# A change to a kernel

A Trainium2 kernel in raw Bass. Each change is traced through the code before it is run; then its result is given, and at the end why.

## The inputs

From the reference program:

~~~python
kernel_name = 'mk_perceiver_d1_seqx_r4_73dd31'
~~~

The reference program's inputs, by name, type and shape:

~~~text
x: float32 [1, 128, 512]
ctx_2048: float32 [1, 12544, 512]
mask_BxS2_ff1: float32 [1, 12544]
L0_xattn_Wq: float32 [512, 512]
L0_xattn_bq: float32 [512]
L0_xattn_Wk: float32 [512, 512]
L0_xattn_bk: float32 [512]
L0_xattn_Wv: float32 [512, 512]
L0_xattn_bv: float32 [512]
L0_xattn_Wqf: float32 [64, 32]
L0_xattn_Wkf: float32 [64, 32]
L0_xattn_Wo: float32 [512, 512]
L0_xattn_bo: float32 [512]
L0_attn_w_qkv: float32 [1536, 512]
L0_attn_w_swiglu: float32 [4096, 512]
L0_attn_w_out: float32 [512, 2048]
L0_ffn_w_router: float32 [2, 512]
L0_ffn_w_fc: float32 [2, 2048, 512]
L0_ffn_w_proj: float32 [2, 512, 2048]
~~~

## The kernel

This version passes the check below. Parts that the changes do not touch are left out, as marked.

~~~python
import concourse.bass as bass
from concourse import mybir
from contextlib import ExitStack
P = 128
D = 512
KC = D // P
NH = 16
HD = D // NH
FD = 64
NF = NH * FD
S_CTX = 12544
HALF = 256
CHUNK = 2 * HALF
TILES = CHUNK // P
NH_CTX = S_CTX // HALF
LAST = NH_CTX // 2
LAST_TILES = NH_CTX % 2 * (HALF // P)
NT = S_CTX // P
GRP = P // HD
GF = GRP * FD
NPAIR = NF // P
PAIR = 2 * HD
JOBS = 4
DFF = 2048
LN_EPS = 1e-5
RMS_EPS = 1.1920929e-07
DEN_EPS = 1e-8
CUM_EPS = 1e-6
SWI_HALF = KC * DFF
QKV_AT, SWI_AT = 0, KC * 3 * D
EARLY = SWI_AT + SWI_HALF
PIECE = 1024
NPIECE = EARLY // PIECE
STAGE = EARLY - 8 * PIECE
def perceiver_kernel(nc, x_in, ctx_in, mask_in, wq_in, bq_in, wk_in, bk_in, wv_in, bv_in, bdq_in, bdk_in,
                     bo_in, wo_in, early_in, swib_in, wout_in, wr_in, fc_in, proj_in, ident_in, tri_in, out):
    f32, f32r = mybir.dt.float32, mybir.dt.float32r
    ALU, ACT, AX = mybir.AluOpType, mybir.ActivationFunctionType, mybir.AxisListType
    ctx = ExitStack()
    with ctx:
        def sb(name, shape, dt=f32, where=ctx):
            return where.enter_context(nc.sbuf_tensor(name, shape, dt))
        def sem(name):
            return ctx.enter_context(nc.semaphore(name))
        early = sb("early", [P, EARLY])
        x_sb = sb("x_sb", [P, D])
        ident = sb("ident", [P, P])
# ... lines 48 to 50 left out
        ksum_acc = sb("ksum_acc", [P, NF])
# ... lines 52 to 61 left out
        wk_hi = sb("wk_hi", [P, KC, KC, P], f32r, phase)
        wk_lo = sb("wk_lo", [P, KC, KC, P], f32r, phase)
        ctx_raw = sb("ctx_raw", [P, KC, HALF], f32, phase)
        ctx_hi = sb("ctx_hi", [P, 2, KC, CHUNK], f32r, phase)
        ctx_lo = sb("ctx_lo", [P, 2, KC, CHUNK], f32r, phase)
        wv_hi = sb("wv_hi", [P, KC, D], f32r, phase)
# ... lines 68 to 101 left out
        fc1 = swi_b[:, :].rearrange("p (k n) -> p k n", k=KC)
        def staged(at, n):
            return early[:, STAGE + at:STAGE + at + n]
        wq = staged(0, KC * D).rearrange("p (k n) -> p k n", k=KC)
        wk_raw = staged(KC * D, KC * D).rearrange("p (m k n) -> p m k n", m=KC, k=KC)
        ctx_raw_b = early[:, 0:KC * HALF].rearrange("p (k t) -> p k t", k=KC)
        wv_raw = staged(2 * KC * D, KC * D).rearrange("p (k n) -> p k n", k=KC)
        z0 = staged(3 * KC * D, D)
        z0_T = staged(3 * KC * D + D, D).rearrange("p (k t) -> p k t", k=KC)
# ... lines 111 to 113 left out
        def bank(name):
            return ctx.enter_context(nc.psum_tensor(name, [P, 512], f32))
        k_bank = bank("k_bank")
        v_bank = bank("v_bank")
        f_ps = [bank("f_ps0"), bank("f_ps1")]
        kv_ps = ctx.enter_context(nc.psum_tensor("kv_ps", [P, NPAIR, 2, P], f32))
        kv_bank = [kv_ps[:, 2 * b:2 * b + 2, :, :].rearrange("p a b c -> p (a b c)") for b in range(4)]
        k_first = [k_bank, v_bank, kv_bank[2], kv_bank[3]]
        k_ps, v_ps = [k_bank[:, :], v_bank[:, :]], [kv_bank[1], kv_bank[2]]
        turn_ps = [kv_bank[3], f_ps[1]]
        o_ps = [v_bank[:, 0:D // 2], kv_bank[1][:, 0:D // 2]]
        half_ps = [kv_bank[0][:, 0:D // 2], kv_bank[3][:, 0:D // 2]]
        num_ps, den_ps = kv_bank[0], v_bank
        x_loaded = sem("x_loaded")
        ident_loaded = sem("ident_loaded")
        wk_loaded = [sem("wk_loaded0"), sem("wk_loaded1")]
        bdk_loaded = sem("bdk_loaded")
        bias_loaded = sem("bias_loaded")
        wq_loaded = sem("wq_loaded")
        wv_loaded = sem("wv_loaded")
        mask_loaded = sem("mask_loaded")
        ctx_loaded = sem("ctx_loaded")
        ctxb_loaded = sem("ctxb_loaded")
        early_loaded = sem("early_loaded")
        tail_small_loaded = sem("tail_small_loaded")
# ... lines 139 to 151 left out
        rms_ready = sem("rms_ready")
        wk_hi_ready = sem("wk_hi_ready")
        wk_lo_ready = sem("wk_lo_ready")
        bd_hi_ready = sem("bd_hi_ready")
        bd_lo_ready = sem("bd_lo_ready")
        wv_hi_ready = sem("wv_hi_ready")
        wv_lo_ready = sem("wv_lo_ready")
        z0_ready = sem("z0_ready")
        z0T_done = sem("z0T_done")
        z0T_ready = sem("z0T_ready")
        q_done = sem("q_done")
        q_ready = sem("q_ready")
        qf_done = sem("qf_done")
        qf_ready = sem("qf_ready")
        ctx_hi_ready = sem("ctx_hi_ready")
        ctx_lo_ready = sem("ctx_lo_ready")
        ctx0_lo_ready = sem("ctx0_lo_ready")
        k_done = sem("k_done")
        k_hi_ready = sem("k_hi_ready")
        k_lo_ready = sem("k_lo_ready")
        v_done = sem("v_done")
        v_hi_ready = sem("v_hi_ready")
        v_lo_ready = sem("v_lo_ready")
        f_done = sem("f_done")
        fb_ready = sem("fb_ready")
        fsum_ready = sem("fsum_ready")
# ... lines 178 to 206 left out
        hidT_done = sem("hidT_done")
        hidT_ready = sem("hidT_ready")
        down_done = sem("down_done")
        logit_done = sem("logit_done")
        logit_neg_ready = sem("logit_neg_ready")
        expl_ready = sem("expl_ready")
        fc_done = sem("fc_done")
        fc_half_ready = sem("fc_half_ready")
        out_ready = sem("out_ready")
        block = ctx.enter_context(nc.Block())
        @block.sync
        def _(sp):
            for b in range(2):
                ms = slice(2 * b, 2 * b + 2)
                sp.dma_start(wk_raw[:, ms, :, :], wk_in[:, ms, :, :]).then_inc(wk_loaded[b], 16)
                if b == 0:
                    sp.dma_start(ctx_raw[:, :, :], ctx_in[0, :, :, :]).then_inc(ctx_loaded, 16)
                    sp.dma_start(ctx_raw_b, ctx_in[1, :, :, :]).then_inc(ctxb_loaded, 16)
            sp.dma_start(wv_raw, wv_in).then_inc(wv_loaded, 16)
            sp.dma_start(x_sb[:, :], x_in).then_inc(x_loaded, 16)
            sp.dma_start(ident[:, :], ident_in).then_inc(ident_loaded, 16)
            sp.dma_start(wq, wq_in).then_inc(wq_loaded, 16)
            def load_half(h):
                sp.wait_ge(ctx_lo_ready, 2 * h - 2)
                sp.dma_start(ctx_raw[:, :, :], ctx_in[h, :, :, :]).then_inc(ctx_loaded, 16)
            sp.wait_ge(ctx0_lo_ready, 2)
            load_half(2)
            load_half(3)
            sp.wait_ge(wv_lo_ready, 2)
            sp.wait_ge(bd_lo_ready, 1)
            sp.wait_ge(qf_done, 2)
            with sp.Fori(4, 4 + NPIECE) as h:
                load_half(h)
                sp.dma_start(early[:, bass.ds((h - 4) * PIECE, PIECE)], early_in[h - 4, :, :])\
                  .then_inc(early_loaded, 16)
            with sp.Fori(4 + NPIECE, NH_CTX) as h:
                load_half(h)
            sp.wait_ge(k_done, KC * (LAST + 1))
            sp.dma_start(bv[:, :], bv_in).then_inc(tail_small_loaded, 16)
            sp.dma_start(bo[:, :], bo_in).then_inc(tail_small_loaded, 16)
            sp.dma_start(tri[:, :], tri_in).then_inc(tail_small_loaded, 16)
            sp.dma_start(w_router[:, :, :], wr_in).then_inc(tail_small_loaded, 16)
            sp.wait_ge(kv_done, NT + 1)
            sp.wait_ge(ksumT_done, 1)
            sp.dma_start(w_o[:, :, :], wo_in).then_inc(wo_loaded, 16)
            sp.dma_start(swi_b[:, :], swib_in).then_inc(swib_loaded, 16)
            sp.dma_start(w_out[:, :, :], wout_in).then_inc(wout_loaded, 16)
            sp.dma_start(fc0[:, :, :], fc_in[0, :, :, :]).then_inc(fc0_loaded, 16)
            sp.wait_ge(u_done, 2)
            sp.dma_start(proj0, proj_in[0, :, :, :]).then_inc(proj0_loaded, 16)
            sp.wait_ge(u_done, 4)
            sp.dma_start(fc1, fc_in[1, :, :, :]).then_inc(fc1_loaded, 16)
            sp.wait_ge(down_done, 2)
            sp.dma_start(w_out[:, :, :], proj_in[1, :, :, :]).then_inc(proj1_loaded, 16)
            for b in range(2):
                cols = slice(b * D // 2, (b + 1) * D // 2)
                sp.wait_ge(out_ready, b + 1)
                sp.dma_start(out[0, :, cols], hid[:, 0, cols]).then_inc(out_stored, 16)
            sp.wait_ge(out_stored, 32)
        @block.gpsimd
        def _(pool):
            pool.memset(half[:, :], -0.5).then_inc(consts_set, 1)
            pool.memset(ones[:, :], 1.0).then_inc(consts_set, 1)
            pool.memset(ksum_acc[:, :], 0.0).then_inc(consts_set, 1)
            def rstd(n, col, m):
                pool.wait_ge(var_ready, n)
                pool.tensor_tensor(stat[:, col:col + m], stat[:, col:col + m],
                                   half[:, 0:1].to_broadcast([P, m]), ALU.pow).then_inc(rstd_ready, 1)
            def split_ctx_low(g, s, t):
                pool.wait_ge(ctx_hi_ready, g - 1)
                cols = slice(t * P, (t + 1) * P)
                pool.tensor_tensor(ctx_lo[:, s, :, cols], ctx_raw[:, :, t % 2 * P:(t % 2 + 1) * P],
                                   ctx_hi[:, s, :, cols].bitcast(f32), ALU.subtract).then_inc(ctx_lo_ready, 1)
            def add_features(n, t, first=False):
                pool.wait_ge(kf_ready, n + 1)
                pool.wait_ge(consts_set, 3) if first else pool.wait_ge(ksum_added, n)
                pool.tensor_tensor(ksum_acc[:, :].rearrange("p (j f) -> p j f", f=P),
                                   ksum_acc[:, :].rearrange("p (j f) -> p j f", f=P), kf[:, t % 2, :, :], ALU.add)\
                    .then_inc(ksum_added, 1)
            def period(c, s, splits=TILES):
                n = TILES * c
                for t in range(TILES):
                    if t < splits:
                        split_ctx_low(n + 2 * TILES + t, s, t)
                    add_features(n + t, t)
            for b in range(2):
                pool.wait_ge(ctx_hi_ready, b + 1)
                cols = slice(b * HALF, (b + 1) * HALF)
                pool.tensor_tensor(ctx_lo[:, 0, KC - 1, cols], (ctx_raw, ctx_raw_b)[b][:, KC - 1, :],
                                   ctx_hi[:, 0, KC - 1, cols].bitcast(f32), ALU.subtract).then_inc(ctx_lo_ready, 1)
            pool.wait_ge(consts_set, 3)
            rstd(1, 8, 1)
            pool.wait_ge(wv_hi_ready, 1)
            pool.tensor_tensor(wv_lo[:, KC // 2:KC, :], wv_raw[:, KC // 2:KC, :],
                               wv_hi[:, KC // 2:KC, :].bitcast(f32), ALU.subtract).then_inc(wv_lo_ready, 1)
            for t in range(TILES):
                split_ctx_low(TILES + t, 1, t)
            for t in range(TILES):
                split_ctx_low(2 * TILES + t, 0, t)
                add_features(t, t, first=t == 0)
            with pool.Fori(1, LAST - 3, 2) as c:
                period(c, 1)
                period(c + 1, 0)
            period(LAST - 3, 1)
            period(LAST - 2, 0, splits=LAST_TILES)
            period(LAST - 1, 1, splits=0)
            pool.wait_ge(k_done, KC * (LAST + 1))
            pool.memset(kv_k[:, :, :], 0.0).then_inc(kv_zero, 1)
            pool.memset(ksum_k[:, :, :], 0.0).then_inc(kv_zero, 1)
            pool.wait_ge(tail_small_loaded, 16 * 4)
            pool.wait_ge(den_left, 1)
            pool.tensor_tensor(att[:, :].rearrange("p (h e) -> p h e", h=NH),
                               bv[:, :].rearrange("p (h e) -> p h e", h=NH),
                               den[:, :].unsqueeze(2).to_broadcast([P, NH, HD]), ALU.mult).then_inc(bv_den_ready, 1)
            rstd(2, 8, 2)
            for i in range(2):
                pool.wait_ge(squares_ready, i + 1)
                pool.tensor_tensor(stat[:, 10 + i:11 + i], stat[:, 10 + i:11 + i], rms_eps[:, :], ALU.add)\
                    .then_inc(square_eps, 1)
                pool.wait_ge(square_eps, i + 1)
                pool.tensor_tensor(stat[:, 10 + i:11 + i], stat[:, 10 + i:11 + i], half[:, 0:1], ALU.pow)\
                    .then_inc(rms_ready, 1)
            rstd(3, 8, 1)
        @block.scalar
        def _(act):
            act.wait_ge(consts_set, 1)
            act.activation(stat[:, 31:32], half[:, :], ACT.Copy)
            act.dma_start(bias_cols[:, 0:KC], bq_in).then_inc(bias_loaded, 16)
            act.dma_start(bias_cols[:, KC:2 * KC], bk_in).then_inc(bias_loaded, 16)
            act.dma_start(bdk, bdk_in).then_inc(bdk_loaded, 16)
            act.dma_start(bdq, bdq_in).then_inc(wq_loaded, 16)
            act.dma_start(mask[:, :], mask_in).then_inc(mask_loaded, 16)
            def split_ctx_high(h, s, t):
                act.wait_ge(ctx_loaded, 16 * h)
                act.activation(ctx_hi[:, s, :, t * P:(t + 1) * P], ctx_raw[:, :, t % 2 * P:(t % 2 + 1) * P], ACT.Copy)\
                   .then_inc(ctx_hi_ready, 1)
            def keys_high(c, s, m, src, n):
                act.wait_ge(k_done, KC * c + m + 1)
                for h in range(2):
                    rows = slice(PAIR * h, PAIR * (h + 1))
                    act.activation(keys_2[rows, s, 2 * m + h, 0:n], src[rows, 0:n], ACT.Identity,
                                   bias=bias_cols[rows, KC + m:KC + m + 1]).then_inc(k_hi_ready, 1)
            def values_high(n, t, first, bank=v_bank):
                act.wait_ge(v_done, n + 1)
                if not first:
                    act.wait_ge(kv_done, n - 1)
                act.activation(v_2[:, t % 2, :, 0, :], bank[:, :].rearrange("p (j e) -> p j e", e=PAIR),
                               ACT.Copy).then_inc(v_hi_ready, 1)
            def features_share(n, i, first):
                job = JOBS * n + i
                act.wait_ge(f_done, job + 1)
                if not (first and i < 2):
                    act.wait_ge(fsum_ready, job - 1)
                act.activation(fb[:, i % 2, :, :], f_ps[i % 2][:, :].rearrange("p (j x f) -> p j x f", j=2, x=2)
                               [:, :, 1, :], ACT.Copy).then_inc(fb_ready, 1)
            def features_high(n, t):
                act.wait_ge(kf_ready, n + 1)
                act.activation(kf_2[:, t % 2, :, 0, :], kf[:, t % 2, :, :], ACT.Copy).then_inc(kf_hi_ready, 1)
            def features_high_last(b):
                act.wait_ge(kf_ready, NT + b)
                js = slice(b * NPAIR // 2, (b + 1) * NPAIR // 2)
                act.activation(kf_2[:, 1, js, 0, :], kf[:, 1, js, :], ACT.Copy).then_inc(kf_hi_ready, 1)
            def tile(n, t, first=False, keys=(), splits=()):
                features_share(n, 0, first and t == 0)
                if not (first and t == 0):
                    features_high(n - 1, t - 1)
                features_share(n, 1, first and t == 0)
                values_high(n, t, first)
                for x in splits:
                    split_ctx_high(*x)
                features_share(n, 2, False)
                features_share(n, 3, False)
                for k in keys:
                    keys_high(*k)
            def tile_last(n, t):
                features_share(n, 0, False)
                features_high(n - 1, t - 1)
                for i in (1, 2):
                    features_share(n, i, False)
                values_high(n, t, False, k_bank if t else v_bank)
                features_share(n, 3, False)
            def period(c, s, splits=TILES, keys=CHUNK):
                n = TILES * c
                for t in range(TILES):
                    tile(n + t, t, keys=((c + 1, 1 - s, t, k_bank, keys),),
                         splits=((2 * c + 4 + t // 2, s, t),) if t < splits else ())
            def split_wk_high(b):
                ms = slice(2 * b, 2 * b + 2)
                act.wait_ge(wk_loaded[b], 16)
                act.activation(wk_hi[:, ms, :, :], wk_raw[:, ms, :, :], ACT.Copy).then_inc(wk_hi_ready, 1)
            split_wk_high(0)
            act.wait_ge(ctx_loaded, 16)
            act.activation(ctx_hi[:, 0, :, 0:HALF], ctx_raw[:, :, :], ACT.Copy).then_inc(ctx_hi_ready, 1)
            act.wait_ge(ctxb_loaded, 16)
            act.activation(ctx_hi[:, 0, :, HALF:CHUNK], ctx_raw_b, ACT.Copy).then_inc(ctx_hi_ready, 1)
            split_wk_high(1)
            act.wait_ge(bdk_loaded, 16)
            act.activation(bd[:, 0, :], bdk, ACT.Copy).then_inc(bd_hi_ready, 1)
            act.wait_ge(wv_loaded, 16)
            act.activation(wv_hi[:, :, :], wv_raw, ACT.Copy).then_inc(wv_hi_ready, 1)
            act.wait_ge(bias_loaded, 32)
            for m in range(KC):
                keys_high(0, 0, m, k_first[m], CHUNK)
                split_ctx_high(2 + m // 2, 1, m)
            for t in range(TILES):
                tile(t, t, first=t < 2, keys=((1, 1, t, k_bank, CHUNK),), splits=((4 + t // 2, 0, t),))
            with act.Fori(1, LAST - 3, 2) as c:
                period(c, 1)
                period(c + 1, 0)
            period(LAST - 3, 1)
            period(LAST - 2, 0, splits=LAST_TILES)
            period(LAST - 1, 1, splits=0, keys=HALF)
            for t in range(LAST_TILES):
                tile_last(NT - LAST_TILES + t, t)
# ... lines 421 to 424 left out
            for h in range(2):
                rows, cols = slice(FD * h, FD * (h + 1)), slice(HD * h, HD * (h + 1))
                last = act.activation(ksum_k[rows, :, cols],
                                      v_bank[rows, :].rearrange("p (j e) -> p j e", e=PAIR)[:, :, cols], ACT.Copy)
# ... lines 429 to 455 left out
            for n in range(2 * DFF // D):
                act.wait_ge(fc_done, n + 1)
                if n >= 2:
                    act.wait_ge(hid_ready, DFF // D + n - 1)
                act.activation(gate[:, n % 2, :], k_ps[n % 2], ACT.Copy, scale=0.5)\
                   .then_inc(fc_half_ready, 1)
        @block.tensor
        def _(pe):
            def three(out_ps, st_hi, st_lo, mv_hi, mv_lo, start, stop, **kw):
                pe.matmul(out_ps, st_lo, mv_hi, start=start, stop=False, **kw)
                pe.matmul(out_ps, st_hi, mv_lo, start=False, stop=False, **kw)
                return pe.matmul(out_ps, st_hi, mv_hi, start=False, stop=stop, **kw)
            def keys_0(m, b):
                cols = slice(b * HALF, (b + 1) * HALF)
                for k in range(KC):
                    last = three(k_first[m][:, cols], wk_hi[:, m, k, :], wk_lo[:, m, k, :], ctx_hi[:, 0, k, cols],
                                 ctx_lo[:, 0, k, cols], k == 0, k == KC - 1)
                if b == 1:
                    last.then_inc(k_done, 1)
            def keys(c, s, m, jobs, n=CHUNK):
                pe.wait_ge(ctx_lo_ready, TILES * c + n // P - 2)
                pe.wait_ge(k_lo_ready, 2 * (KC * c + m))
                for k in range(KC):
                    last = three(k_bank[:, 0:n], wk_hi[:, m, k, :], wk_lo[:, m, k, :],
                                 ctx_hi[:, s, k, 0:n], ctx_lo[:, s, k, 0:n], k == 0, k == KC - 1)
                    if k == KC - 1:
                        last.then_inc(k_done, 1)
                    if k % 2 == 0:
                        feature_job(*jobs[k // 2])
            def value_step(n, s, t, k, bank=v_bank):
                last = three(bank[:, :], ctx_hi[:, s, k, t * P:(t + 1) * P], ctx_lo[:, s, k, t * P:(t + 1) * P],
                             wv_hi[:, k, :], wv_lo[:, k, :], k == 0, k == KC - 1)
                if k == KC - 1:
                    last.then_inc(v_done, 1)
            def values(n, s, t, jobs):
                pe.wait_ge(v_lo_ready, n)
                for k in range(KC):
                    value_step(n, s, t, k)
                    if k % 2 == 0:
                        feature_job(*jobs[k // 2])
            def values_last(n, s, t, jobs):
                pe.wait_ge(v_lo_ready, n - t)
                if t == 1:
                    pe.wait_ge(k_lo_ready, 2 * KC * (LAST + 1))
                for k in range(KC):
                    value_step(n, s, t, k, k_bank if t else v_bank)
                    feature_job(*jobs[k])
                    if t == 1 and k in (1, 2):
                        if k == 1:
                            pe.wait_ge(v_lo_ready, NT - 1)
                            pe.wait_ge(ksum_added, NT - LAST_TILES)
                        feature_sums(0, k - 1)
            def values_0(jobs):
# ... lines 509 to 521 left out
                value_step(0, 0, 0, 3)
            def feature_job(c, s, n, t, i, first=False):
                if t == 0:
                    pe.wait_ge(k_lo_ready, 2 * (KC * c + i + 1))
                if not (first and t == 0 and i < 2):
                    pe.wait_ge(fsum_ready, JOBS * n + i - 1)
                for j in (2 * i, 2 * i + 1):
                    last = pe.matmul(f_ps[i % 2][:, (j % 2) * 2 * P:(j % 2 + 1) * 2 * P],
                                     keys_2[:, s, j, t * P:(t + 1) * P], bd[:, :, :].rearrange("p x f -> p (x f)"),
                                     start=True, stop=True)
                last.then_inc(f_done, 1)
            def key_values(n, t, first=False):
                pe.wait_ge(v_lo_ready, n + 1)
                pe.wait_ge(kf_lo_ready, n + 1)
                for j in range(NPAIR):
                    last = key_value(j, t, first and j % 2 == 0, False)
                last.then_inc(kv_done, 1)
            def key_value(j, t, start, stop):
                return pe.matmul(kv_ps[:, j, :, :].rearrange("p x f -> p (x f)"),
                                 v_2[:, t % 2, j, :, :].rearrange("p x e -> p (x e)"),
                                 kf_2[:, t % 2, j, :, :].rearrange("p x f -> p (x f)"),
                                 start=start, stop=stop, skip_group_check=True)
            def feature_sums(part, b):
                for j in range(b * NPAIR // 2, (b + 1) * NPAIR // 2):
                    last = pe.matmul(v_bank[:, j * PAIR:(j + 1) * PAIR],
                                     kf[:, part - 1, j, :] if part else ksum_acc[:, j * P:(j + 1) * P], ones[:, :],
                                     start=part == 0 and j == 0, stop=part == LAST_TILES, skip_group_check=True)
                return last
            def period_0():
                for t in range(TILES):
# ... lines 552 to 560 left out
                    if t > 0:
                        key_values(t - 1, t + 1, first=t == 1)
            def period(c, s, n_keys=CHUNK):
                n = TILES * c
                for t in range(TILES):
                    jobs = [(c, s, n + t, t, i) for i in range(JOBS)]
                    values(n + t, s, t, jobs[0:2])
                    keys(c + 1, 1 - s, t, jobs[2:4], n_keys)
                    key_values(n + t - 1, t + 1)
            def period_last(c, s):
# ... lines 571 to 581 left out
                for b in range(2):
# ... lines 583 to 585 left out
                    last.then_inc(kv_done, 1)
            def keep_warm(n, by=None, of=None):
                for _ in range(n):
                    pe.matmul(k_bank[:, :], ident[:, :] if by is None else by, x_sb[:, :] if of is None else of,
                              start=True, stop=True)
            def transposes(ps, src):
                for k in range(KC):
                    last = pe.transpose(ps[:, k * P:(k + 1) * P], src[:, k * P:(k + 1) * P], ident[:, :])
                return last
            def rows(ps, act_t, w, at, start=True, stop=True, turned=0, n=D):
                for k in range(KC):
                    if turned and k % 2 == 0:
                        pe.wait_ge(actT_ready, 2 * turned - 1 + k // 2)
                    last = pe.matmul(ps, act_t[:, k, :], w[:, k, at:at + n], start=start and k == 0,
                                     stop=stop and k == KC - 1)
                return last
            pe.wait_ge(consts_set, 3)
            keep_warm(6, ksum_acc[:, 0:P], ksum_acc[:, 0:D])
            pe.wait_ge(wk_lo_ready, 1)
            for b in range(2):
                pe.wait_ge(ctx0_lo_ready, b + 1)
                pe.wait_ge(ctx_lo_ready, b + 1)
                keys_0(0, b)
                keys_0(1, b)
            pe.wait_ge(wk_lo_ready, 2)
            for m in (2, 3):
                for b in range(2):
                    keys_0(m, b)
                if m == 2:
                    pe.wait_ge(ident_loaded, 16)
                    pe.wait_ge(z0_ready, 2)
                    transposes(f_ps[0], z0).then_inc(z0T_done, 1)
            pe.wait_ge(z0T_ready, 1)
            pe.wait_ge(wq_loaded, 32)
            for m in range(KC):
                for k in range(KC):
                    last = pe.matmul(f_ps[1][:, m * P:(m + 1) * P], wq[:, k, m * P:(m + 1) * P],
                                     z0_T[:, k, :], start=k == 0, stop=k == KC - 1)
            last.then_inc(q_done, 1)
            pe.wait_ge(bd_lo_ready, 1)
# ... lines 626 to 651 left out
            last.then_inc(num_done, 1)
            def turn(n, src, ps):
                for b in range(2):
                    pe.wait_ge(act_ready, 2 * n - 1 + b)
                    for k in (0, 1):
                        last = pe.transpose(ps[b][:, k * P:(k + 1) * P], src[:, (2 * b + k) * P:(2 * b + k + 1) * P],
                                            ident[:, :])
                    last.then_inc(actT_done, 1)
# ... lines 660 to 669 left out
            for k in range(KC):
                last = pe.matmul(k_ps[0], act_T[:, k, :], w_qkv[:, k, 0:D], start=k == 0, stop=k == KC - 1)
                if k == 2:
                    pe.wait_ge(expk_ready, 1)
                    pe.matmul(f_ps[0][:, :], tri[:, :], wexp, start=True, stop=True).then_inc(cum_done, 1)
            last.then_inc(qkv_done, 1)
            rows(v_ps[0], act_T, w_qkv, 2 * D).then_inc(qkv_done, 1)
            pe.wait_ge(wval_ready, 1)
            pe.matmul(f_ps[1][:, :], tri[:, :], wval, start=True, stop=True).then_inc(cum_done, 1)
            turn(3, att, turn_ps)
            def hidden_turn(n):
                pe.wait_ge(hid_ready, n + 1)
                if n >= 2:
                    pe.wait_ge(hidT_ready, n - 1)
                transposes(f_ps[n % 2], hid[:, n % 2, :]).then_inc(hidT_done, 1)
            def hidden_down(n, w, at, first, last_one):
                pe.wait_ge(hidT_ready, n + 1)
                for b, k in ([(b, k) for b in range(2) for k in range(KC)] if last_one else
                             [(b, k) for k in range(KC) for b in range(2)]):
                    last = pe.matmul(half_ps[b], hid_T2[n % 2][:, k, :], w[:, at + k, b * D // 2:(b + 1) * D // 2],
                                     start=first and k == 0, stop=last_one and k == KC - 1)
                    if last_one and k == KC - 1:
                        last.then_inc(down_done, 1)
# ... lines 693 to 730 left out
                    hidden_down(nd + m, proj0 if m < nd else w_out, (m % nd) * KC, m == 0, n == 2 * nd + 1)
        @block.vector
        def _(dve):
            links = [0]
            def link(ins):
                links[0] += 1
                ins.then_inc(chain, 1)
                dve.wait_ge(chain, links[0])
            halves = [slice(0, D // 2), slice(D // 2, D)]
            def layer_norm(n, dst, src, ready):
                link(dve.bn_stats(stat[:, 0:6], src))
                link(dve.bn_aggr(stat[:, 6:8], stat[:, 0:6]))
                dve.tensor_scalar(stat[:, 8:9], stat[:, 7:8], LN_EPS, None, ALU.add).then_inc(var_ready, 1)
                dve.wait_ge(rstd_ready, n)
                for cols in halves:
                    dve.tensor_scalar(dst[:, cols], src[:, cols], stat[:, 6:7], stat[:, 8:9],
                                      ALU.subtract, ALU.mult).then_inc(ready, 1)
            def keys_low(c, s, m, src, n):
                for h in range(2):
                    dve.wait_ge(k_hi_ready, 2 * (KC * c + m) + h + 1)
                    rows, other = slice(PAIR * h, PAIR * (h + 1)), slice(PAIR * (1 - h), PAIR * (2 - h))
                    dve.scalar_tensor_tensor(
                        out=keys_2[other, s, 2 * m + h, 0:n], in0=src[rows, 0:n],
                        scalar=bias_cols[rows, KC + m:KC + m + 1],
                        in1=keys_2[rows, s, 2 * m + h, 0:n].bitcast(f32), op0=ALU.add, op1=ALU.subtract)\
                       .then_inc(k_lo_ready, 1)
            def values_low(n, t, bank=v_bank):
                dve.wait_ge(v_hi_ready, n + 1)
                dve.tensor_tensor(v_2[:, t % 2, :, 1, :], bank[:, :].rearrange("p (j e) -> p j e", e=PAIR),
                                  v_2[:, t % 2, :, 0, :].bitcast(f32), ALU.subtract).then_inc(v_lo_ready, 1)
            def features_sum(n, t, i, first):
                if i == 0 and not first:
                    dve.wait_ge(ksum_added, n - 1)
                    dve.wait_ge(kf_lo_ready, n - 1)
                dve.wait_ge(fb_ready, JOBS * n + i + 1)
                dve.tensor_tensor(kf[:, t % 2, 2 * i:2 * i + 2, :],
                                  f_ps[i % 2][:, :].rearrange("p (j x f) -> p j x f", j=2, x=2)[:, :, 0, :],
                                  fb[:, i % 2, :, :], ALU.add).then_inc(fsum_ready, 1)
            def masked_features(n, t):
                dve.wait_ge(fsum_ready, JOBS * n + JOBS)
                dve.tensor_scalar(kf[:, t % 2, :, :], kf[:, t % 2, :, :], 0.0, mask[:, bass.ds(n, 1)], ALU.max,
                                  ALU.mult)\
                   .then_inc(kf_ready, 1)
            def features_low(n, t):
                dve.wait_ge(kf_hi_ready, n + 1)
                dve.tensor_tensor(kf_2[:, t % 2, :, 1, :], kf[:, t % 2, :, :], kf_2[:, t % 2, :, 0, :].bitcast(f32),
                                  ALU.subtract)\
                   .then_inc(kf_lo_ready, 1)
            def features_low_last(b):
                js = slice(b * NPAIR // 2, (b + 1) * NPAIR // 2)
                dve.wait_ge(kf_hi_ready, NT + b)
                dve.tensor_tensor(kf_2[:, 1, js, 1, :], kf[:, 1, js, :], kf_2[:, 1, js, 0, :].bitcast(f32),
                                  ALU.subtract).then_inc(kf_lo_ready, 1)
            def masked_features_last(b):
                js = slice(b * NPAIR // 2, (b + 1) * NPAIR // 2)
                dve.tensor_scalar(kf[:, 1, js, :], kf[:, 1, js, :], 0.0, mask[:, NT - 1:NT], ALU.max, ALU.mult)\
                   .then_inc(kf_ready, 1)
            def tile(n, t, first=False, keys=()):
                features_sum(n, t, 0, first)
                if not (first and t == 0):
                    features_low(n - 1, t - 1)
                features_sum(n, t, 1, False)
                if first and t == 0:
                    queries_out()
                values_low(n, t)
                for i in range(2, JOBS):
                    features_sum(n, t, i, False)
                masked_features(n, t)
                for k in keys:
                    keys_low(*k)
            def tile_last(n, t):
                features_sum(n, t, 0, False)
                features_low(n - 1, t - 1)
                for i in (1, 2):
                    features_sum(n, t, i, False)
                values_low(n, t, k_bank if t else v_bank)
                features_sum(n, t, 3, False)
                if t < LAST_TILES - 1:
                    masked_features(n, t)
            def period(c, s, keys=CHUNK):
                n = TILES * c
                for t in range(TILES):
                    tile(n + t, t, keys=((c + 1, 1 - s, t, k_bank, keys),))
            def queries_out():
                for b in range(2):
                    dve.wait_ge(qf_done, b + 1)
                    dve.tensor_scalar(qf_T[:, 4 * b:4 * b + 4, :], kv_bank[b].rearrange("p (k t) -> p k t", k=4),
                                      0.0, None, ALU.max).then_inc(qf_ready, 1)
            def wk_low(b):
                ms = slice(2 * b, 2 * b + 2)
                dve.wait_ge(wk_hi_ready, b + 1)
                dve.tensor_tensor(wk_lo[:, ms, :, :], wk_raw[:, ms, :, :], wk_hi[:, ms, :, :].bitcast(f32),
                                  ALU.subtract).then_inc(wk_lo_ready, 1)
            def ctx0_low(b):
                cols = slice(b * HALF, (b + 1) * HALF)
                dve.wait_ge(ctx_hi_ready, b + 1)
                dve.tensor_tensor(ctx_lo[:, 0, 0:KC - 1, cols], (ctx_raw, ctx_raw_b)[b][:, 0:KC - 1, :],
                                  ctx_hi[:, 0, 0:KC - 1, cols].bitcast(f32), ALU.subtract).then_inc(ctx0_lo_ready, 1)
            wk_low(0)
            ctx0_low(0)
            ctx0_low(1)
            wk_low(1)
            dve.wait_ge(bd_hi_ready, 1)
            dve.tensor_tensor(bd[:, 1, :], bdk, bd[:, 0, :].bitcast(f32), ALU.subtract)\
               .then_inc(bd_lo_ready, 1)
            dve.wait_ge(x_loaded, 16)
            layer_norm(1, z0, x_sb[:, :], z0_ready)
            dve.wait_ge(wv_hi_ready, 1)
            dve.tensor_tensor(wv_lo[:, 0:KC // 2, :], wv_raw[:, 0:KC // 2, :],
                              wv_hi[:, 0:KC // 2, :].bitcast(f32), ALU.subtract).then_inc(wv_lo_ready, 1)
            dve.wait_ge(bias_loaded, 32)
            keys_low(0, 0, 0, k_first[0], CHUNK)
            keys_low(0, 0, 1, k_first[1], CHUNK)
            dve.wait_ge(z0T_done, 1)
            dve.tensor_copy(z0_T, f_ps[0][:, :].rearrange("p (k t) -> p k t", k=KC)).then_inc(z0T_ready, 1)
            keys_low(0, 0, 2, k_first[2], CHUNK)
            dve.wait_ge(q_done, 1)
            for m in range(KC):
                last = dve.tensor_scalar(q_T[:, m, :], f_ps[1][:, m * P:(m + 1) * P], bias_cols[:, m:m + 1],
                                         None, ALU.add)
            last.then_inc(q_ready, 1)
            keys_low(0, 0, 3, k_first[3], CHUNK)
            dve.wait_ge(mask_loaded, 16)
            for t in range(TILES):
                tile(t, t, first=t < 2, keys=((1, 1, t, k_bank, CHUNK),))
            with dve.Fori(1, LAST - 3, 2) as c:
                period(c, 1)
                period(c + 1, 0)
            period(LAST - 3, 1)
            period(LAST - 2, 0)
            period(LAST - 1, 1, keys=HALF)
            for t in range(LAST_TILES):
                tile_last(NT - LAST_TILES + t, t)
# ... lines 864 to 883 left out
            def by_head(a):
                return a.rearrange("p (h e) -> p h e", h=NH)
            def per_head(a):
                return a.unsqueeze(2).to_broadcast([P, NH, HD])
# ... lines 888 to 894 left out
            def turned(n):
                for b in range(2):
                    dve.wait_ge(actT_done, 2 * n - 1 + b)
                    dve.tensor_copy(act_T[:, 2 * b:2 * b + 2, :],
                                    turn_ps[b][:, 0:2 * P].rearrange("p (k t) -> p k t", k=2))\
                       .then_inc(actT_ready, 1)
            turned(1)
            link(dve.tensor_tensor(x1[:, :], x_sb[:, :], bo[:, :], ALU.add))
            def centered(done, n, ps):
                for b, cols in enumerate(halves):
                    dve.wait_ge(done, n + b)
                    link(dve.tensor_tensor(x1[:, cols], x1[:, cols], ps[b], ALU.add))
                    link(dve.bn_stats(moments[:, b, :], x1[:, cols]))
                link(dve.bn_aggr(stat[:, 6:8], moments[:, :, :].rearrange("p b s -> p (b s)")))
                for cols in halves:
                    dve.tensor_scalar(att[:, cols], x1[:, cols], stat[:, 6:7], None, ALU.subtract).then_inc(act_ready, 1)
            centered(o_done, 1, o_ps)
            dve.tensor_scalar(stat[:, 8:9], stat[:, 7:8], LN_EPS, None, ALU.add)
# ... lines 913 to 927 left out
            for cols in halves:
                dve.tensor_tensor(att[:, cols], f_ps[1][:, cols], rcum[:, cols], ALU.mult).then_inc(act_ready, 1)
            turned(3)
            def hidden_turned(n):
                dve.wait_ge(hidT_done, n + 1)
                dve.tensor_copy(hid_T2[n % 2][:, :, :], f_ps[n % 2][:, :].rearrange("p (k t) -> p k t", k=KC))\
                   .then_inc(hidT_ready, 1)
# ... lines 935 to 966 left out
            for b, cols in enumerate(halves):
                dve.wait_ge(down_done, 3 + b)
                dve.tensor_tensor(hid[:, 0, cols], x1[:, cols], half_ps[b], ALU.add).then_inc(out_ready, 1)
def kernel(**inputs):
    import numpy as np
# ... lines 972 to 974 left out
    def by_in(w):
        n_out, n_in = w.shape
        return w.T.reshape(n_in // P, P, n_out).transpose(1, 0, 2)
    def blocks(w, heads):
        b = np.zeros((HD * heads, FD * heads), w.dtype)
        for h in range(heads):
            b[HD * h:HD * (h + 1), FD * h:FD * (h + 1)] = w.T
        return b
# ... lines 983 to 986 left out
    arrays = {
# ... lines 988 to 997 left out
        "bdk": np.tile(blocks(a["L0_xattn_Wkf"], 2), (2, 1)),
# ... lines 999 to 1011 left out
    args = [nc.dram_tensor(k, v.shape, mybir.dt.from_np(v.dtype), kind="ExternalInput").ap()
            for k, v in arrays.items()]
    args.append(nc.dram_tensor("out_0", (1, P, D), mybir.dt.float32, kind="ExternalOutput").ap())
# ... lines 1015 to 1018 left out
~~~

## The check

Each version is built for the chip and then run in the instruction-level simulator with its race detector on. The run must end, and the outputs must be finite and agree with the reference within bounds. A version can fail by a data race, a semaphore race, a deadlock, NaN or inf, wrong values, a read of memory that it has not written, or a refusal by the build. The simulator fills memory that was never written with NaN and refuses most reads of bytes that still belong to an earlier tile.

## Change 1, to the kernel above

~~~diff
--- before.py
+++ after.py
@@ -126,7 +126,8 @@
         num_ps, den_ps = kv_bank[0], v_bank
         x_loaded = sem("x_loaded")
         ident_loaded = sem("ident_loaded")
-        wk_loaded = [sem("wk_loaded0"), sem("wk_loaded1")]
+        wk_loaded = [sem(f"wk_loaded{i}") for i in range(3)]
+        ctxa_loaded = [sem("ctxa_loaded0"), sem("ctxa_loaded1")]
         bdk_loaded = sem("bdk_loaded")
         bias_loaded = sem("bias_loaded")
         wq_loaded = sem("wq_loaded")
@@ -165,6 +166,7 @@
         qf_ready = sem("qf_ready")
         ctx_hi_ready = sem("ctx_hi_ready")
         ctx_lo_ready = sem("ctx_lo_ready")
+        ctx0_hi_ready = sem("ctx0_hi_ready")
         ctx0_lo_ready = sem("ctx0_lo_ready")
         k_done = sem("k_done")
         k_hi_ready = sem("k_hi_ready")
@@ -213,25 +215,32 @@
         fc_done = sem("fc_done")
         fc_half_ready = sem("fc_half_ready")
         out_ready = sem("out_ready")
+        wk_parts = [slice(0, 1), slice(1, 2), slice(2, 4)]
+        ctx0_parts = [(ctx_raw, slice(0, 2), 0), (ctx_raw, slice(2, 4), 0), (ctx_raw_b, slice(0, 2), HALF),
+                      (ctx_raw_b, slice(2, 4), HALF)]
         block = ctx.enter_context(nc.Block())
         @block.sync
         def _(sp):
+            def load_wk(i):
+                sp.dma_start(wk_raw[:, wk_parts[i], :, :], wk_in[:, wk_parts[i], :, :]).then_inc(wk_loaded[i], 16)
+            load_wk(0)
             for b in range(2):
-                ms = slice(2 * b, 2 * b + 2)
-                sp.dma_start(wk_raw[:, ms, :, :], wk_in[:, ms, :, :]).then_inc(wk_loaded[b], 16)
-                if b == 0:
-                    sp.dma_start(ctx_raw[:, :, :], ctx_in[0, :, :, :]).then_inc(ctx_loaded, 16)
-                    sp.dma_start(ctx_raw_b, ctx_in[1, :, :, :]).then_inc(ctxb_loaded, 16)
+                ks = ctx0_parts[b][1]
+                sp.dma_start(ctx_raw[:, ks, :], ctx_in[0, :, ks, :]).then_inc(ctxa_loaded[b], 16)
+            load_wk(1)
+            load_wk(2)
+            sp.dma_start(x_sb[:, :], x_in).then_inc(x_loaded, 16)
+            sp.dma_start(ctx_raw_b, ctx_in[1, :, :, :]).then_inc(ctxb_loaded, 16)
+            sp.dma_start(ident[:, :], ident_in).then_inc(ident_loaded, 16)
             sp.dma_start(wv_raw, wv_in).then_inc(wv_loaded, 16)
-            sp.dma_start(x_sb[:, :], x_in).then_inc(x_loaded, 16)
-            sp.dma_start(ident[:, :], ident_in).then_inc(ident_loaded, 16)
             sp.dma_start(wq, wq_in).then_inc(wq_loaded, 16)
             def load_half(h):
-                sp.wait_ge(ctx_lo_ready, 2 * h - 2)
+                sp.wait_ge(ctx_lo_ready, 2 * h - 4)
                 sp.dma_start(ctx_raw[:, :, :], ctx_in[h, :, :, :]).then_inc(ctx_loaded, 16)
             sp.wait_ge(ctx0_lo_ready, 2)
-            load_half(2)
-            load_half(3)
+            sp.dma_start(ctx_raw[:, :, :], ctx_in[2, :, :, :]).then_inc(ctx_loaded, 16)
+            sp.wait_ge(ctx0_lo_ready, 4)
+            sp.dma_start(ctx_raw_b, ctx_in[3, :, :, :]).then_inc(ctx_loaded, 16)
             sp.wait_ge(wv_lo_ready, 2)
             sp.wait_ge(bd_lo_ready, 1)
             sp.wait_ge(qf_done, 2)
@@ -272,10 +281,10 @@
                 pool.wait_ge(var_ready, n)
                 pool.tensor_tensor(stat[:, col:col + m], stat[:, col:col + m],
                                    half[:, 0:1].to_broadcast([P, m]), ALU.pow).then_inc(rstd_ready, 1)
-            def split_ctx_low(g, s, t):
-                pool.wait_ge(ctx_hi_ready, g - 1)
+            def split_ctx_low(g, s, t, raw=ctx_raw):
+                pool.wait_ge(ctx_hi_ready, g - TILES + 1)
                 cols = slice(t * P, (t + 1) * P)
-                pool.tensor_tensor(ctx_lo[:, s, :, cols], ctx_raw[:, :, t % 2 * P:(t % 2 + 1) * P],
+                pool.tensor_tensor(ctx_lo[:, s, :, cols], raw[:, :, t % 2 * P:(t % 2 + 1) * P],
                                    ctx_hi[:, s, :, cols].bitcast(f32), ALU.subtract).then_inc(ctx_lo_ready, 1)
             def add_features(n, t, first=False):
                 pool.wait_ge(kf_ready, n + 1)
@@ -289,18 +298,13 @@
                     if t < splits:
                         split_ctx_low(n + 2 * TILES + t, s, t)
                     add_features(n + t, t)
-            for b in range(2):
-                pool.wait_ge(ctx_hi_ready, b + 1)
-                cols = slice(b * HALF, (b + 1) * HALF)
-                pool.tensor_tensor(ctx_lo[:, 0, KC - 1, cols], (ctx_raw, ctx_raw_b)[b][:, KC - 1, :],
-                                   ctx_hi[:, 0, KC - 1, cols].bitcast(f32), ALU.subtract).then_inc(ctx_lo_ready, 1)
             pool.wait_ge(consts_set, 3)
             rstd(1, 8, 1)
             pool.wait_ge(wv_hi_ready, 1)
             pool.tensor_tensor(wv_lo[:, KC // 2:KC, :], wv_raw[:, KC // 2:KC, :],
                                wv_hi[:, KC // 2:KC, :].bitcast(f32), ALU.subtract).then_inc(wv_lo_ready, 1)
             for t in range(TILES):
-                split_ctx_low(TILES + t, 1, t)
+                split_ctx_low(TILES + t, 1, t, (ctx_raw, ctx_raw_b)[t // 2])
             for t in range(TILES):
                 split_ctx_low(2 * TILES + t, 0, t)
                 add_features(t, t, first=t == 0)
@@ -336,9 +340,9 @@
             act.dma_start(bdk, bdk_in).then_inc(bdk_loaded, 16)
             act.dma_start(bdq, bdq_in).then_inc(wq_loaded, 16)
             act.dma_start(mask[:, :], mask_in).then_inc(mask_loaded, 16)
-            def split_ctx_high(h, s, t):
-                act.wait_ge(ctx_loaded, 16 * h)
-                act.activation(ctx_hi[:, s, :, t * P:(t + 1) * P], ctx_raw[:, :, t % 2 * P:(t % 2 + 1) * P], ACT.Copy)\
+            def split_ctx_high(h, s, t, raw=ctx_raw):
+                act.wait_ge(ctx_loaded, 16 * (h - 1))
+                act.activation(ctx_hi[:, s, :, t * P:(t + 1) * P], raw[:, :, t % 2 * P:(t % 2 + 1) * P], ACT.Copy)\
                    .then_inc(ctx_hi_ready, 1)
             def keys_high(c, s, m, src, n):
                 act.wait_ge(k_done, KC * c + m + 1)
@@ -390,24 +394,34 @@
                 for t in range(TILES):
                     tile(n + t, t, keys=((c + 1, 1 - s, t, k_bank, keys),),
                          splits=((2 * c + 4 + t // 2, s, t),) if t < splits else ())
-            def split_wk_high(b):
-                ms = slice(2 * b, 2 * b + 2)
-                act.wait_ge(wk_loaded[b], 16)
-                act.activation(wk_hi[:, ms, :, :], wk_raw[:, ms, :, :], ACT.Copy).then_inc(wk_hi_ready, 1)
+            def split_wk_high(i):
+                act.wait_ge(wk_loaded[i], 16)
+                act.activation(wk_hi[:, wk_parts[i], :, :], wk_raw[:, wk_parts[i], :, :], ACT.Copy).then_inc(wk_hi_ready, 1)
+            def split_ctx0_high(i):
+                raw, ks, at = ctx0_parts[i]
+                act.activation(ctx_hi[:, 0, ks, at:at + HALF], raw[:, ks, :], ACT.Copy).then_inc(ctx0_hi_ready, 1)
             split_wk_high(0)
-            act.wait_ge(ctx_loaded, 16)
-            act.activation(ctx_hi[:, 0, :, 0:HALF], ctx_raw[:, :, :], ACT.Copy).then_inc(ctx_hi_ready, 1)
+            for i in range(2):
+                act.wait_ge(ctxa_loaded[i], 16)
+                split_ctx0_high(i)
+            split_wk_high(1)
+            split_wk_high(2)
             act.wait_ge(ctxb_loaded, 16)
-            act.activation(ctx_hi[:, 0, :, HALF:CHUNK], ctx_raw_b, ACT.Copy).then_inc(ctx_hi_ready, 1)
-            split_wk_high(1)
+            split_ctx0_high(2)
+            split_ctx0_high(3)
             act.wait_ge(bdk_loaded, 16)
             act.activation(bd[:, 0, :], bdk, ACT.Copy).then_inc(bd_hi_ready, 1)
-            act.wait_ge(wv_loaded, 16)
-            act.activation(wv_hi[:, :, :], wv_raw, ACT.Copy).then_inc(wv_hi_ready, 1)
             act.wait_ge(bias_loaded, 32)
             for m in range(KC):
                 keys_high(0, 0, m, k_first[m], CHUNK)
-                split_ctx_high(2 + m // 2, 1, m)
+                if m == 0:
+                    act.wait_ge(wv_loaded, 16)
+                    act.activation(wv_hi[:, :, :], wv_raw, ACT.Copy).then_inc(wv_hi_ready, 1)
+                if m == 1:
+                    split_ctx_high(2, 1, 0)
+                    split_ctx_high(2, 1, 1)
+            for t in (2, 3):
+                split_ctx_high(3, 1, t, ctx_raw_b)
             for t in range(TILES):
                 tile(t, t, first=t < 2, keys=((1, 1, t, k_bank, CHUNK),), splits=((4 + t // 2, 0, t),))
             with act.Fori(1, LAST - 3, 2) as c:
@@ -465,15 +479,17 @@
                 pe.matmul(out_ps, st_lo, mv_hi, start=start, stop=False, **kw)
                 pe.matmul(out_ps, st_hi, mv_lo, start=False, stop=False, **kw)
                 return pe.matmul(out_ps, st_hi, mv_hi, start=False, stop=stop, **kw)
-            def keys_0(m, b):
+            def keys_0(m, b, first=False):
                 cols = slice(b * HALF, (b + 1) * HALF)
                 for k in range(KC):
+                    if first and k % 2 == 0:
+                        pe.wait_ge(ctx0_lo_ready, 2 * b + k // 2 + 1)
                     last = three(k_first[m][:, cols], wk_hi[:, m, k, :], wk_lo[:, m, k, :], ctx_hi[:, 0, k, cols],
                                  ctx_lo[:, 0, k, cols], k == 0, k == KC - 1)
                 if b == 1:
                     last.then_inc(k_done, 1)
             def keys(c, s, m, jobs, n=CHUNK):
-                pe.wait_ge(ctx_lo_ready, TILES * c + n // P - 2)
+                pe.wait_ge(ctx_lo_ready, TILES * (c - 1) + n // P)
                 pe.wait_ge(k_lo_ready, 2 * (KC * c + m))
                 for k in range(KC):
                     last = three(k_bank[:, 0:n], wk_hi[:, m, k, :], wk_lo[:, m, k, :],
@@ -600,18 +616,14 @@
                                      stop=stop and k == KC - 1)
                 return last
             pe.wait_ge(consts_set, 3)
-            keep_warm(6, ksum_acc[:, 0:P], ksum_acc[:, 0:D])
-            pe.wait_ge(wk_lo_ready, 1)
-            for b in range(2):
-                pe.wait_ge(ctx0_lo_ready, b + 1)
-                pe.wait_ge(ctx_lo_ready, b + 1)
-                keys_0(0, b)
-                keys_0(1, b)
-            pe.wait_ge(wk_lo_ready, 2)
-            for m in (2, 3):
-                for b in range(2):
-                    keys_0(m, b)
-                if m == 2:
+            keep_warm(3, ksum_acc[:, 0:P], ksum_acc[:, 0:D])
+            for m in range(KC):
+                if m < 3:
+                    pe.wait_ge(wk_lo_ready, m + 1)
+                keys_0(m, 0, m == 0)
+            for m in range(KC):
+                keys_0(m, 1, m == 0)
+                if m == 0:
                     pe.wait_ge(ident_loaded, 16)
                     pe.wait_ge(z0_ready, 2)
                     transposes(f_ps[0], z0).then_inc(z0T_done, 1)
@@ -737,10 +749,11 @@
                 ins.then_inc(chain, 1)
                 dve.wait_ge(chain, links[0])
             halves = [slice(0, D // 2), slice(D // 2, D)]
-            def layer_norm(n, dst, src, ready):
+            def moments_of(src):
                 link(dve.bn_stats(stat[:, 0:6], src))
                 link(dve.bn_aggr(stat[:, 6:8], stat[:, 0:6]))
                 dve.tensor_scalar(stat[:, 8:9], stat[:, 7:8], LN_EPS, None, ALU.add).then_inc(var_ready, 1)
+            def normed(n, dst, src, ready):
                 dve.wait_ge(rstd_ready, n)
                 for cols in halves:
                     dve.tensor_scalar(dst[:, cols], src[:, cols], stat[:, 6:7], stat[:, 8:9],
@@ -816,34 +829,37 @@
                     dve.wait_ge(qf_done, b + 1)
                     dve.tensor_scalar(qf_T[:, 4 * b:4 * b + 4, :], kv_bank[b].rearrange("p (k t) -> p k t", k=4),
                                       0.0, None, ALU.max).then_inc(qf_ready, 1)
-            def wk_low(b):
-                ms = slice(2 * b, 2 * b + 2)
-                dve.wait_ge(wk_hi_ready, b + 1)
-                dve.tensor_tensor(wk_lo[:, ms, :, :], wk_raw[:, ms, :, :], wk_hi[:, ms, :, :].bitcast(f32),
-                                  ALU.subtract).then_inc(wk_lo_ready, 1)
-            def ctx0_low(b):
-                cols = slice(b * HALF, (b + 1) * HALF)
-                dve.wait_ge(ctx_hi_ready, b + 1)
-                dve.tensor_tensor(ctx_lo[:, 0, 0:KC - 1, cols], (ctx_raw, ctx_raw_b)[b][:, 0:KC - 1, :],
-                                  ctx_hi[:, 0, 0:KC - 1, cols].bitcast(f32), ALU.subtract).then_inc(ctx0_lo_ready, 1)
+            def wk_low(i):
+                dve.wait_ge(wk_hi_ready, i + 1)
+                dve.tensor_tensor(wk_lo[:, wk_parts[i], :, :], wk_raw[:, wk_parts[i], :, :],
+                                  wk_hi[:, wk_parts[i], :, :].bitcast(f32), ALU.subtract).then_inc(wk_lo_ready, 1)
+            def ctx0_low(i):
+                raw, ks, at = ctx0_parts[i]
+                dve.wait_ge(ctx0_hi_ready, i + 1)
+                dve.tensor_tensor(ctx_lo[:, 0, ks, at:at + HALF], raw[:, ks, :],
+                                  ctx_hi[:, 0, ks, at:at + HALF].bitcast(f32), ALU.subtract).then_inc(ctx0_lo_ready, 1)
             wk_low(0)
             ctx0_low(0)
             ctx0_low(1)
             wk_low(1)
+            wk_low(2)
+            dve.wait_ge(x_loaded, 16)
+            moments_of(x_sb[:, :])
+            ctx0_low(2)
+            ctx0_low(3)
+            normed(1, z0, x_sb[:, :], z0_ready)
             dve.wait_ge(bd_hi_ready, 1)
             dve.tensor_tensor(bd[:, 1, :], bdk, bd[:, 0, :].bitcast(f32), ALU.subtract)\
                .then_inc(bd_lo_ready, 1)
-            dve.wait_ge(x_loaded, 16)
-            layer_norm(1, z0, x_sb[:, :], z0_ready)
+            dve.wait_ge(bias_loaded, 32)
+            keys_low(0, 0, 0, k_first[0], CHUNK)
+            dve.wait_ge(z0T_done, 1)
+            dve.tensor_copy(z0_T, f_ps[0][:, :].rearrange("p (k t) -> p k t", k=KC)).then_inc(z0T_ready, 1)
             dve.wait_ge(wv_hi_ready, 1)
             dve.tensor_tensor(wv_lo[:, 0:KC // 2, :], wv_raw[:, 0:KC // 2, :],
                               wv_hi[:, 0:KC // 2, :].bitcast(f32), ALU.subtract).then_inc(wv_lo_ready, 1)
-            dve.wait_ge(bias_loaded, 32)
-            keys_low(0, 0, 0, k_first[0], CHUNK)
-            keys_low(0, 0, 1, k_first[1], CHUNK)
-            dve.wait_ge(z0T_done, 1)
-            dve.tensor_copy(z0_T, f_ps[0][:, :].rearrange("p (k t) -> p k t", k=KC)).then_inc(z0T_ready, 1)
-            keys_low(0, 0, 2, k_first[2], CHUNK)
+            for m in (1, 2):
+                keys_low(0, 0, m, k_first[m], CHUNK)
             dve.wait_ge(q_done, 1)
             for m in range(KC):
                 last = dve.tensor_scalar(q_T[:, m, :], f_ps[1][:, m * P:(m + 1) * P], bias_cols[:, m:m + 1],
~~~

### Trace

1. Hunks in order.
- Semaphores: `wk_loaded` grows to three, and `ctxa_loaded[0..1]` and `ctx0_hi_ready` are new.
- `wk_parts` and `ctx0_parts` name the pieces of `wk_raw`, `ctx_raw` and `ctx_raw_b`.
- SP: the opening loads are reordered. Half 0 goes in two pieces. `load_half` waits 2h-4. Halves 2 and 3 become two direct loads, to `ctx_raw` and `ctx_raw_b`, both on `ctx_loaded`.
- Pool: `split_ctx_low` gets `raw` and waits g-3. The slot-0 low split is removed.
- ACT: `split_ctx_high` gets `raw` and waits 16(h-1). The opening splits are rewritten, and the `wv_hi` split moves after the first key block.
- PE: `keys_0` waits inside its k loop, `keys` waits 4(c-1)+n/128, warm-up drops to 3, and the order is all first halves, then all second halves.
- DVE: `layer_norm` is split into `moments_of` and `normed`; `wk_low` and `ctx0_low` are re-pieced; `bd` and `wv_lo` move.

2. Opening pieces. `ctx_raw` arrives under `ctxa_loaded[0]` for k 0:2 and `ctxa_loaded[1]` for k 2:4, each with a single 16 and its own wait. `wk_loaded[i]` is also one DMA per semaphore. `ctx_raw_b` waits on `ctxb_loaded`, again a single DMA. Every source piece is written before ACT reads it. DVE then waits `ctx0_hi_ready, i + 1`, and ACT issues parts 0, 1, 2, 3 in that order. `wk_hi_ready` likewise runs 1, 2, 3. These hold.

3. Could PE read an unfinished piece? In `keys_0(0, 0, True)`, k=0 waits `ctx0_lo_ready` 1 and k=2 waits 2. In `keys_0(0, 1, True)` the waits are 3 and 4. `wk_lo_ready` is awaited at 1, 2, 3, and 3 covers m=2 and m=3. DVE now writes all four k of `ctx_lo` slot 0, so the removed Pool block leaves no gap. Each start/stop group in a bank ends before the second column half of that bank starts. The Trainium skill's PSUM page says `first_mm` clears bits, not data, so the finished first half survives. Closed.

4. Counting `ctx_lo_ready` and `ctx_hi_ready` without the two old increments. Chunk 1 gives 1 to 4. Pool at g=4+t waits `ctx_hi_ready` t+1, which are ACT's four chunk-1 splits. In a period at c=1, g=12+t waits 9+t: four for chunk 1, four for chunk 2, then t+1. PE `keys(1, ...)` waits 4. For the last chunk, c=24 and n=256 give 4·23+2=94; halves 2 to 48 make 47·2=94. The waits agree.

5. Reuse of the raw buffers. Half 2 overwrites `ctx_raw` after `ctx0_lo_ready` 2, when DVE has read both pieces, and ACT earlier still. Half 3 overwrites `ctx_raw_b` after 4. `load_half(4)` waits `ctx_lo_ready` 4, covering Pool's tiles 0,1 from `ctx_raw` and 2,3 from `ctx_raw_b`; the following early piece 0 writes `early[:, 0:1024]`, the bytes of `ctx_raw_b`, after that same wait. `load_half(5)` waits 6, after both tiles of half 4. No byte is overwritten early.

6. Is any wait on `ctx_loaded` ambiguous? SP issues
`sp.dma_start(ctx_raw[:, :, :], ctx_in[2, :, :, :]).then_inc(ctx_loaded, 16)`
then `sp.wait_ge(ctx0_lo_ready, 4)`, then
`sp.dma_start(ctx_raw_b, ctx_in[3, :, :, :]).then_inc(ctx_loaded, 16)`.
ACT's `split_ctx_high(2, 1, 0)` waits `ctx_loaded` 16 and reads `ctx_raw`.

7. What separates the two DMAs? `ctx0_lo_ready` 4 comes from DVE's `ctx0_low(3)`, which needs `ctx0_hi_ready` 4, which needs ACT's `split_ctx0_high(3)`, which needs `ctxb_loaded` 16, the load of half 1. DVE's other work before it (`wk_low(2)`, `x_loaded`, the moments) also never touches `ctx_loaded`. ACT's first `ctx_loaded` wait comes after `keys_high(0, 0, 1, ...)`, later than `split_ctx0_high(3)`. Nothing on this chain needs half 2 to have landed, so half 3 can be in flight beside it.

8. Does the shared SP queue order them? The Trainium skill's DMA page says completion is not FIFO per issuing engine, and that two in-flight DMAs sharing a semaphore let a wait for the first pass on the second's engine increments. So 16 can be made of, say, 8 from half 2 and 8 from half 3 while partitions of `ctx_raw` are still old. Reading `ctx_raw` is then unordered against its DMA.

9. Was this so earlier? Formerly `load_half(3)` waited `ctx_lo_ready` 4, which needed half 2 split by ACT and Pool, so only one `ctx_loaded` DMA was outstanding. The replacement drops that link. Half 3's wait for 32 is sound, since it is the sum of both; 48 for half 4 is sound, since its issue follows `ctx_lo_ready` 4. The other shared counts printed, `bias_loaded` 32, `wq_loaded` 32 and `tail_small_loaded` 64, all wait for the whole sum. The wait for 16 alone is met by different increments.

10. Deadlock. ACT runs key block 0 after PE's `keys_0(0, 1)`, needing `bdk`, bias and half 1. PE's transposes wait `z0_ready` 2; DVE reaches `normed` after `ctx0_low(3)`, and Pool's `rstd(1)` needs only the constants and `var_ready` 1. DVE's `keys_low(0, 0, 0)` needs `k_done` 1, already issued before the transposes. `z0T_ready` precedes the wait for `wv_hi_ready`, which ACT issues after key block 0. `q_done` follows. No cycle appears.

11. DVE neighbours. `bn_stats` and `bn_aggr` are followed by `link` waits; `normed` waits `rstd_ready` 1, after Pool has seen `var_ready`, and `ctx0_low` touches none of `stat`. Operands are SBUF f32 or f32r as in the replaced instructions, and `ctx_raw_b` is a plain view. Lines of kernel, values_0, period_0 and period_last are partly left out, and whether they call the removed `layer_norm` cannot be seen.

12. Weighing. Counts, buffer reuse and PSUM groups hold. The one fault followed to its end is `ctx_loaded`: two unserialised DMAs increment it while ACT waits for 16. The accompanying stale read of `ctx_raw` is its consequence and depends on timing; the ambiguous wait is present on every schedule of the program's ordering. The forecast is a semaphore race on `ctx_loaded`.

Verdict before the run: it fails with a semaphore race (chance of passing: 10 in 100).

### Result

The version failed with a semaphore race.

~~~text
SemaphoreRace: Activation (I-361) waits for semaphore $112 ctx_loaded >= 16, which can be met by SP (I-63) (incremented it to 16) and also by SP (I-65) (incremented it to 32): on hardware the wait may pass after either.
~~~

## Trying a fix

Steps 6 to 9 found this fault. Activation's I-361 is the `ctx_loaded` wait of `split_ctx_high(2, 1, 0)`; SP's I-63 loads half 2 (to 16) and I-65 half 3 (to 32). Half 2 needs a semaphore on which no other load is outstanding.

~~~diff
--- before.py
+++ after.py
@@ -239,5 +239,5 @@
                 sp.dma_start(ctx_raw[:, :, :], ctx_in[h, :, :, :]).then_inc(ctx_loaded, 16)
             sp.wait_ge(ctx0_lo_ready, 2)
-            sp.dma_start(ctx_raw[:, :, :], ctx_in[2, :, :, :]).then_inc(ctx_loaded, 16)
+            sp.dma_start(ctx_raw[:, :, :], ctx_in[2, :, :, :]).then_inc(ctxa_loaded[0], 16)
             sp.wait_ge(ctx0_lo_ready, 4)
             sp.dma_start(ctx_raw_b, ctx_in[3, :, :, :]).then_inc(ctx_loaded, 16)
@@ -341,6 +341,6 @@
             act.dma_start(bdq, bdq_in).then_inc(wq_loaded, 16)
             act.dma_start(mask[:, :], mask_in).then_inc(mask_loaded, 16)
-            def split_ctx_high(h, s, t, raw=ctx_raw):
-                act.wait_ge(ctx_loaded, 16 * (h - 1))
+            def split_ctx_high(h, s, t, raw=ctx_raw, first=False):
+                act.wait_ge(ctxa_loaded[0], 32) if first else act.wait_ge(ctx_loaded, 16 * (h - 2))
                 act.activation(ctx_hi[:, s, :, t * P:(t + 1) * P], raw[:, :, t % 2 * P:(t % 2 + 1) * P], ACT.Copy)\
                    .then_inc(ctx_hi_ready, 1)
@@ -419,6 +419,6 @@
                     act.activation(wv_hi[:, :, :], wv_raw, ACT.Copy).then_inc(wv_hi_ready, 1)
                 if m == 1:
-                    split_ctx_high(2, 1, 0)
-                    split_ctx_high(2, 1, 1)
+                    split_ctx_high(2, 1, 0, first=True)
+                    split_ctx_high(2, 1, 1, first=True)
             for t in (2, 3):
                 split_ctx_high(3, 1, t, ctx_raw_b)
~~~

Half 2 raises `ctxa_loaded[0]` to 32 only after `ctx0_lo_ready` 2, hence after ACT's wait for 16. On `ctx_loaded`, half 3 makes 16 and half 4 makes 32, matching `16 * (h - 2)`; half 4 is issued after `ctx_lo_ready` 4, so half 3 has been split. Both halves may still be in flight together. The risk is another fault behind this one, perhaps in an omitted line; the printed counts show none. Chance of passing: 86 in 100.

The patched version passed the check.

The pass confirms that `ctxa_loaded[0]` at 32 for half 2, with `16 * (h - 2)` for the later halves, clears the reported race and that no second fault stood behind it in this check; the patched version was not run on a chip. It cures the fault: each wait now has one set of increments. No overlap is given up, since halves 2 and 3 may still be in flight together. No other printed place needs the same repair.

## Why change 1 failed

The rule comes from the message and from the DMA page of the Trainium skill: a wait that takes one load's count alone needs a semaphore that no load outside that count can raise before the counted load has landed. Before the change, the wait of `load_half(3)` protected these lines, since it implied that half 2 had been loaded and split.

A chip could be harmed: eight engines finishing both loads give 16 while other partitions of `ctx_raw` hold half 0 (not run); the page reports such stale reads on trn2.

The trace in hindsight. Steps 6 to 8 decided it, and they hold: the wait for 16 stands beside two loads that nothing serialises. Recounted: step 4's 4·23+2 = 94 equals 47·2 for halves 2 to 48; step 5's waits of 4 and 6 follow from 2h-4; step 9's former wait is 2·3-2 = 4, and 16(h-1) gives 32 and 48 for halves 3 and 4. Step 9's list of shared counts leaves out `out_stored`, whose wait for 32 also takes the whole sum, and `early_loaded`, whose waits are not printed. The patched version keeps the buffer reuse of step 5, the order of step 10 and the new counts of `ctx_lo_ready`, so its pass settles those doubts for the check. Step 11 left open whether unprinted lines call `layer_norm`; the patched version still lacks that name, so its build answers that. The finding itself did not rest on left-out lines.

To carry over. When a change lets a second load be issued earlier into a spare buffer, check whether the wait that used to separate it from the previous load on the same semaphore still implies that the previous load has landed. If neither it nor any other wait or drain does, a wait for the earlier load's count alone can be met by increments of both.
